# A change to a kernel

A Trainium2 kernel in raw Bass. Each change is traced through the code before it is run; then its result is given, and at the end why.

## The inputs

From the reference program:

~~~python
kernel_name = 'mk_flamingo_gated_d2_seqx_r8_2fed6c'
~~~

The reference program's inputs, by name, type and shape:

~~~text
x: float32 [8, 128, 256]
ctx_2048: float32 [8, 128, 256]
g_xattn: float32 [2]
g_ffn: float32 [2]
L0_xattn_ssm_kernel: float32 [16, 256]
L0_xattn_D: float32 [16]
L0_ffn_w_gate: float32 [256, 8]
L0_ffn_w_gate_up: float32 [8, 256, 256]
L0_ffn_w_down: float32 [8, 128, 256]
L0_ffn_w_sh_gate_up: float32 [256, 1024]
L0_ffn_w_sh_down: float32 [512, 256]
L1_ffn_w_router: float32 [256, 32]
L1_ffn_corr_bias: float32 [32]
L1_ffn_gate_w: float32 [32, 256, 176]
L1_ffn_up_w: float32 [32, 256, 176]
L1_ffn_down_w: float32 [32, 176, 256]
L1_ffn_sh_gate_w: float32 [256, 352]
L1_ffn_sh_up_w: float32 [256, 352]
L1_ffn_sh_down_w: float32 [352, 256]
~~~

## The kernel

This version passes the check below. Parts that the changes do not touch are left out, as marked.

~~~python
from contextlib import ExitStack
import numpy as np
import concourse.bass as bass
from concourse import mybir
from concourse.alu_op_type import AluOpType as ALU
F32 = mybir.dt.float32
F32R = mybir.dt.float32r
BF16 = mybir.dt.bfloat16
U32 = mybir.dt.uint32
ACT = mybir.ActivationFunctionType
AX = mybir.AxisListType
P = 128
B, S, D = 8, 128, 256
T = B * S
KT = D // P
HALF = 512
NHALF = T // HALF
HB = HALF // S
A_HEADS, A_HD = 16, 8
C_HEADS, C_HD = 16, 16
TH = P // C_HD
HQ = 4
NQ = C_HEADS // HQ
TOEP = 4
EPS = 1e-5
# ... lines 26 to 28 left out
EXPERTS = [8, 32]
TOPK = [2, 6]
GROUPS, GSIZE, TOPG = 8, 4, 4
HID = [128, 176]
SHARED = [4, 3]
ROUTED = [E * M // P for E, M in zip(EXPERTS, HID)]
NT = [s + r for s, r in zip(SHARED, ROUTED)]
CHUNK = 16
GU = 2 * KT * P
WCOLS = GU + D
def build(nc, a, out):
    with ExitStack() as ctx:
# ... lines 41 to 44 left out
        X = sb("X", [P, B, D])
        xh = sb("xh", [P, B, D])
        xT_hi = sb("xT_hi", [P, KT, T], F32R)
        xT_lo = sb("xT_lo", [P, KT, T], F32R)
        ident = sb("ident", [P, P])
        ident_bf = sb("ident_bf", [P, P], BF16)
        gates = sb("gates", [P, 4])
        tgates = sb("tgates", [P, 4])
        bnst = sb("bnst", [P, B, 6])
        mv = sb("mv", [P, B, 2])
        rstd = sb("rstd", [P, B])
        nt1 = sb("nt1", [P, B])
        nt2 = sb("nt2", [P, B])
        magic = sb("magic", [P, B], U32)
# ... lines 59 to 63 left out
        w_raw = sb("w_raw", [P, 2, WCOLS])
        bias1 = sb("bias1", [P, EXPERTS[1]])
        wr = [sb(f"wr{n}", [P, KT, EXPERTS[n]]) for n in range(2)]
        h_hi = [sb(f"h_hi{k}", [P, T], F32R) for k in range(2)]
        h_lo = [sb(f"h_lo{k}", [P, T], F32R) for k in range(2)]
        w_hi = [sb(f"w_hi{k}", [P, WCOLS], F32R) for k in range(2)]
        w_lo = [sb(f"w_lo{k}", [P, WCOLS], F32R) for k in range(2)]
        ARENA = 15 * 1024
        arena = sb("arena", [P, ARENA])
        at = [0]
# ... lines 74 to 88 left out
        at[0] = 0
        sg = take(T)
        hh = take(T)
        cb = [take(T) for _ in range(2)]
# ... lines 93 to 98 stand in the diff
        scan = [counts[:, n, :, :] for n in range(2)]
        ties, picked = counts[:, 2, :, 0:EXPERTS[1]], counts[:, 3, :, 0:EXPERTS[1]]
# ... lines 101 to 104 left out
        at[0] = 0
        Sm = [take(HQ, S) for _ in range(2)]
# ... lines 107 to 112 stand in the diff
        rC = [take(C_HEADS) for _ in range(2)]
        psum = ctx.enter_context(nc.psum_tensor("psum", [P, 8, HALF], F32))
        bank = [psum[:, k, :] for k in range(8)]
        in_x = [sem(f"in_x{h}") for h in range(NHALF)]
# ... lines 117 to 119 left out
        in_toep = [sem(f"in_toep{k}") for k in range(TOEP)]
        pool_const, pool_kbd0, pool_v1 = sem("pool_const"), sem("pool_kbd0"), sem("pool_v1")
        dve_step = sem("dve_step")
        act_gates = sem("act_gates")
        norm_ready = sem("norm_ready")
        xt_ready = sem("xt_ready")
        xt_out = sem("xt_out")
        xlo_ready = sem("xlo_ready")
        kv_ready, conv_done, prod_ready, conv_out = (sem(n) for n in
            ("kv_ready", "conv_done", "prod_ready", "conv_out"))
# ... lines 130 to 136 stand in the diff
        c_in = [[sem(f"c_in{n}_{k}") for k in range(2)] for n in range(2)]
        (xr_ready, q_T, q_out, s_ready, mx_ready, sm_ready, exp_done, pt_ready, pt_out, pv_ready, o_out) = (
            sem(n) for n in ("xr_ready", "q_T", "q_out", "s_ready", "mx_ready", "sm_ready", "exp_done",
                             "pt_ready", "pt_out", "pv_ready", "o_out"))
        c_stats = sem("c_stats")
        out_done = sem("out_done")
        comb_dram = [nc.dram_tensor("comb_rows0", (EXPERTS[0], T), F32, kind="Internal").ap(),
                     nc.dram_tensor("comb_rows1", (ROUTED[1] * P // CHUNK, T), F32, kind="Internal").ap()]
# ... lines 145 to 152 stand in the diff
            sp.dma_start(lag_rows[:, P:], a["lags"]).then_inc(in_lags, 16)
            sp.dma_start(skip[:], a["skip"].unsqueeze(1)).then_inc(in_lags, 16)
            sp.dma_start(kT, a["ctx_T_rev"]).then_inc(in_kT, 16)
            sp.wait_ge(lags_ready, 2)
            sp.dma_start(lag_dram, lag_rows[:]).then_inc(lags_out, 16)
            sp.wait_ge(lags_out, 16)
# ... lines 159 to 163 left out
            with sp.Fori(1, A_HEADS // TOEP) as i:
                for k in range(TOEP):
                    sp.wait_ge(conv_done, TOEP * i + (k + 1 - TOEP))
                    load_toep(TOEP * i + k, k)
            sp.wait_ge(pool_kbd0, 1)
            for h in range(TH):
                rows = slice(h * C_HD, (h + 1) * C_HD)
                for t in range(KT):
                    sp.dma_start(KBD[rows, :, t, h, :], a["ctx_T"][t, rows]).then_inc(in_kbd, 16)
# ... lines 173 to 179 stand in the diff
                        src = comb_dram[0][r].unsqueeze(0).broadcast_to([P, T])
                        sp.dma_start(cb[k], src).then_inc(c_in[n][k], 16)
                    else:
                        c = P // CHUNK
                        src = comb_dram[1][bass.ds(r * c, c), :].unsqueeze(1).broadcast_to([c, CHUNK, T])
                        sp.dma_start(cb[k], src).then_inc(c_in[n][k], 16)
# ... lines 186 to 201 left out
                with sp.Fori(0, routed_pairs[n] - 1) as i:
                    for k in range(2):
                        t = 2 * i + (SHARED[n] + k)
                        weights(t, (SHARED[n] + k) % 2)
# ... lines 206 to 212 stand in the diff
            for q in range(B // 2):
                sp.wait_ge(x_new, 8 + q + 1)
                sp.dma_start(out[2 * q:2 * q + 2].rearrange("b s d -> s b d"), X[:, 2 * q:2 * q + 2, :]).then_inc(out_done, 16)
            sp.wait_ge(out_done, 16 * (B // 2))
        @block.gpsimd
        def _(pool):
# ... lines 219 to 240 left out
            pool.affine_select(out=cmask[:], in_=cmask[:], compare_op=ALU.is_ge, fill=MASK,
                               base=0, pattern=[[0, HQ], [-1, S]], channel_multiplier=1).then_inc(pool_const, 1)
# ... lines 243 to 254 stand in the diff
                act.dma_start(wr[n][:], a[f"wr{n}"]).then_inc(in_small, 16)
            act.dma_start(bias1[:], a["bias1"].unsqueeze(0).broadcast_to([P, EXPERTS[1]])).then_inc(in_small, 16)
            act.dma_start(V[:], a["ctx_v"]).then_inc(in_V, 16)
            act.wait_ge(in_gates, 16)
            act.activation(tgates[:], gates[:], ACT.Tanh).then_inc(act_gates, 1)
# ... lines 260 to 304 stand in the diff
                for t in range(3, S0):
                    step(t, t % 2)
# ... lines 307 to 309 left out
                step(N - 2, N % 2)
                step(N - 1, (N - 1) % 2, last=True)
                for h in range(NHALF):
# ... lines 313 to 318 stand in the diff
                act.copy(qc[k], bank[6][:, 0:D].rearrange("p (t s) -> p t s", t=KT)).then_inc(q_out, 1)
            def exponentials(b, k, j):
                act.wait_ge(sm_ready, NQ * b + (j + 1))
                act.activation(Pm[k][j], Sm[j % 2], ACT.Exp, scale=C_HD ** -0.5).then_inc(exp_done, 1)
            def attend(b, k, last=False, ahead=True):
                for j in range(NQ):
                    act.wait_ge(pt_ready, NQ * b + (j + 1))
                    act.copy(PTs[j % 2], bank[4 + j % 2].rearrange("p (h s) -> p h s", h=HQ)).then_inc(pt_out, 1)
                    if not last:
                        exponentials(b + 1, 1 - k, j)
                    if j == 1 and ahead:
                        queries(b + 2, k)
# ... lines 331 to 334 left out
            attend(0, 0)
            with act.Fori(0, 2) as i:
# ... lines 337 to 342 stand in the diff
        @block.vector
        def _(dve):
            class Chain:
                def __init__(self):
                    self.n = 0
                def add(self, ins):
                    ins.then_inc(dve_step, 1)
                    self.n += 1
                def wait(self):
                    dve.wait_ge(dve_step, self.n)
                def link(self, ins):
                    self.add(ins)
                    self.wait()
# ... lines 356 to 376 stand in the diff
            q3 = qT.rearrange("p t (b s) -> p (t b) s", b=B)
            def weigh(h, k, first=False):
# ... lines 379 to 383 left out
                dve.tensor_tensor(prod[k], y, q, ALU.mult).then_inc(prod_ready, 1)
            def reduce(h, k):
                dve.wait_ge(prod_ready, h + 1)
                dve.tensor_reduce(oA[:, :, bass.ds(h * A_HD, A_HD)], prod[k], AX.X, ALU.add).then_inc(conv_out, 1)
            dve.memset(lag_rows[:, 0:P], 0.0).then_inc(lags_ready, 1)
            dve.wait_ge(in_lags, 32)
            dve.tensor_tensor(lag_rows[:, P:P + 1], lag_rows[:, P:P + 1], skip[:], ALU.add).then_inc(lags_ready, 1)
            for b in range(B):
# ... lines 392 to 400 stand in the diff
            reduce(0, 0)
            with dve.Fori(0, A_HEADS // 2 - 1) as i:
                for k in range(2):
# ... lines 404 to 420 stand in the diff
                chain.wait()
                kth = top8[:, :, K - 1:K].broadcast_to([P, B, E])
                above, tied = picked[:, :, 0:E], ties[:, :, 0:E]
                chain.add(dve.tensor_tensor(above, v, kth, ALU.is_gt))
                chain.add(dve.tensor_tensor(tied, v, kth, ALU.is_equal))
                chain.wait()
                chain.add(dve.tensor_reduce(rs[0], above, AX.X, ALU.add))
                cur, shift = 0, 1
                first = scan[0][:, :, 16:16 + E]
                chain.add(dve.tensor_copy(first, tied))
                chain.wait()
                chain.add(dve.tensor_scalar(rs[1], rs[0], -1.0, float(K), ALU.mult, ALU.add))
                while shift < E:
                    link(dve.tensor_tensor(scan[1 - cur][:, :, 16:16 + E], scan[cur][:, :, 16:16 + E],
                                           scan[cur][:, :, 16 - shift:16 - shift + E], ALU.add))
                    cur, shift = 1 - cur, 2 * shift
                link(dve.tensor_tensor(scan[1 - cur][:, :, 16:16 + E], scan[cur][:, :, 16:16 + E], over(rs[1], E), ALU.is_le))
# ... lines 438 to 444 stand in the diff
            def route0(q):
                E, K = EXPERTS[0], TOPK[0]
                e, p, sel, c = (rt[k][:, :, 0:E] for k in (1, 2, 3, 4))
# ... lines 448 to 456 left out
            def groups1(q):
                E = EXPERTS[1]
# ... lines 459 to 480 left out
                link(dve.tensor_tensor(s4, s4, over(gm, GSIZE), ALU.mult))
                link(dve.tensor_tensor(s4, s4, over(fill, GSIZE), ALU.add))
            def route1(q):
# ... lines 484 to 489 stand in the diff
                    dve.wait_ge(q["whi_gu"], t + 1)
                    dve.tensor_tensor(w_lo[k][:, :GU], w_raw[:, k, :GU], w_hi[k][:, :GU].bitcast(F32),
                                      ALU.subtract).then_inc(q["wlo_gu"], 1)
                def step(t, k, r=None, last=False):
                    if not last:
                        split_gu(t + 1, 1 - k)
                    dve.wait_ge(q["whi_d"], t + 1)
# ... lines 497 to 537 stand in the diff
                with dve.Fori(0, routed_pairs[n] - 1) as i:
                    for k in range(2):
# ... lines 540 to 556 stand in the diff
            def less_maximum(b, j, first=False):
                scores = bank[j].rearrange("p (h s) -> p h s", h=HQ)
                dve.wait_ge(s_ready, NQ * b + (j + 1))
                dve.tensor_reduce(mx[j % 2], scores, AX.X, ALU.max).then_inc(mx_ready, 1)
                dve.wait_ge(mx_ready, NQ * b + (j + 1))
                if not (first and j < 2):
                    dve.wait_ge(exp_done, NQ * b + (j - 1))
                dve.tensor_tensor(Sm[j % 2], scores, over(mx[j % 2], S), ALU.subtract).then_inc(sm_ready, 1)
            def add_heads(b):
# ... lines 566 to 569 left out
                dve.tensor_scalar(rC[1], rC[0], tgates[:, 1:2], None, ALU.mult).then_inc(o_out, 1)
                dve.wait_ge(o_out, 4 * b + 2)
                dve.tensor_tensor(oC, o[:, :, 0:C_HD], over(rC[1], C_HD), ALU.mult).then_inc(o_out, 1)
                dve.wait_ge(o_out, 4 * b + 3)
                xb = X[:, bass.ds(b, 1), :].rearrange("p o d -> p (o d)")
# ... lines 575 to 586 stand in the diff
                for j in range(NQ):
                    if not last:
# ... lines 589 to 618 stand in the diff
                pe.wait_ge(in_toep[slot], landed)
                if not first:
                    pe.wait_ge(prod_ready, h - 1)
                near, far = toep[slot][:, 0:P], toep[slot][:, P:D]
                kv0, kv1 = (kv[k][:, t * B:(t + 1) * B].rearrange("p b j i -> p (b j i)") for t in range(KT))
# ... lines 624 to 633 stand in the diff
                for k in range(TOEP):
                    convolve(TOEP * i + k, k, 16 * i + 16)
            pe.wait_ge(conv_out, A_HEADS)
            for q in range(B // 2):
                for b in (2 * q, 2 * q + 1):
                    for t in range(KT):
                        c = (b % 2) * D + t * P
                        mm = pe.transpose(bank[q][:, c:c + P], oA[:, t * B + b, :], ident[:])
# ... lines 642 to 688 stand in the diff
                down(1, 1)
                pe.wait_ge(q["comb_ready"], 1)
                pe.wait_ge(q["silu_done"], 5)
                pe.wait_ge(q["h_done"], 5)
                for h in range(NHALF):
                    for b in range(h * HB, (h + 1) * HB):
                        c = (b - h * HB) * S
                        mm = pe.transpose(bank[h][0:E, c:c + S], comb[:, b, 0:E], ident[:])
                    mm.then_inc(q["comb_T"], 1)
                pe.wait_ge(q["comb_copied"], 2)
                for t in range(3, S0):
                    gate_up(t, t % 2)
                    down(t - 1, (t - 1) % 2)
                with pe.Fori(0, routed_pairs[n] - 1) as i:
# ... lines 703 to 719 stand in the diff
                if not isinstance(b, int) or b > 0:
                    pe.wait_ge(q_out, b)
                for t in range(KT):
                    mm = pe.transpose(bank[6][:, t * S:(t + 1) * S], xr[k][:, t * P:(t + 1) * P], ident[:])
                mm.then_inc(q_T, 1)
# ... lines 725 to 731 stand in the diff
                pe.matmul(bank[j], qc[k][:, t, :], KBD[:, bass.ds(b, 1), t, h:h + HQ, :].rearrange("p o h s -> p (o h s)"),
                          start=False, stop=True).then_inc(s_ready, 1)
            def values(b, j, wait_out=True):
                pe.wait_ge(pt_out, NQ * b + (j + 1))
                if j == 0 and wait_out:
                    pe.wait_ge(o_out, 4 * b - 1)
                for h in range(HQ):
                    head = HQ * j + h
                    c = head * (C_HD + 1)
                    mm = pe.matmul(bank[7][:, c:c + C_HD + 1], PTs[j % 2][:, h, :],
# ... lines 742 to 744 left out
            def attend(b, k, first=False, last=False, ahead=True):
                for j in range(NQ):
                    if not last:
                        scores(b + 1, 1 - k, j)
                    pe.wait_ge(exp_done, NQ * b + (j + 1))
                    if not (first and j < 2):
                        pe.wait_ge(pt_out, NQ * b + (j - 1))
                    for h in range(HQ):
                        mm = pe.transpose(bank[4 + j % 2][:, h * S:(h + 1) * S], Pm[k][j][:, h, :], ident[:])
                    mm.then_inc(pt_ready, 1)
                    if j == 1 and ahead:
                        queries(b + 2, k)
                    if j > 0:
# ... lines 758 to 763 stand in the diff
            for b in range(2):
# ... lines 765 to 820 left out
~~~

## The check

Each version is built for the chip and then run in the instruction-level simulator with its race detector on. The run must end, and the outputs must be finite and agree with the reference within bounds. A version can fail by a data race, a semaphore race, a deadlock, NaN or inf, wrong values, a read of memory that it has not written, or a refusal by the build. The simulator fills memory that was never written with NaN and refuses most reads of bytes that still belong to an earlier tile.

## Change 1, to the kernel above

~~~diff
--- before.py
+++ after.py
@@ -93,6 +93,7 @@
         combT = take(T)
         yT = take(KT, T)
         xT = take(KT, T)
+        router_words = at[0]
         rt = [take(B, EXPERTS[1]) for _ in range(8)]
         half_words = take(5, B, 16 + EXPERTS[1]).rearrange("p n b e -> p (n b e)").bitcast(BF16)
         counts = half_words.rearrange("p (n b e) -> p n b e", n=10, b=B)
@@ -107,6 +108,7 @@
         Pm = [[take(HQ, S) for _ in range(NQ)] for _ in range(2)]
         PTs = [take(HQ, S) for _ in range(2)]
         qc = [take(KT, S) for _ in range(2)]
+        at[0] = router_words
         xr = [take(D) for _ in range(2)]
         mx = [take(HQ) for _ in range(2)]
         oC = take(C_HEADS, C_HD)
@@ -130,7 +132,7 @@
         oT_ready = sem("oT_ready")
         x_new = sem("x_new")
         names = ("logits", "logits_kept", "router_in", "router_act", "comb_ready", "comb_T", "comb_copied",
-                 "comb_out", "whi_gu", "whi_d", "wlo_gu", "wlo_d", "gu_done", "down_done", "silu_done",
+                 "comb_out", "whi_gu", "whi_d", "first_lo", "wlo_gu", "wlo_d", "gu_done", "down_done", "silu_done",
                  "sc_done", "h_done", "hhi_done", "hlo_done", "y_bank", "y_copied", "yT_ready", "x_full")
         L = [{name: sem(f"{name}{n}") for name in names} for n in range(2)]
         w_in = [[sem(f"w_in{n}_{k}") for k in range(2)] for n in range(2)]
@@ -145,8 +147,13 @@
         lag_dram = nc.dram_tensor("lag_rows_dram", (A_HEADS, P + D), F32, kind="Internal").ap()
         def over(ap, *shape):
             return ap.unsqueeze(len(ap.shape)).broadcast_to([*ap.shape, shape[0]])
-        XBANK = [[2, 3], [5, 6]]
+        XBANK = [[[5, 6], [7, 4]], [[2, 3], [5, 6]]]
+        LOGITS = [5, 4]
         routed_pairs = [ROUTED[n] // 2 for n in range(2)]
+        def turn(t, h):
+            return 2 * h + t + 1 if isinstance(t, int) and t < 2 else 2 * t + (h + 1)
+        def turn_before(t, h):
+            return turn(t - 1, h) if isinstance(t, int) else 2 * t + (h - 1)
         block = ctx.enter_context(nc.Block())
         @block.sync
         def _(sp):
@@ -173,7 +180,10 @@
             def expert_loads(n):
                 q, R = L[n], ROUTED[n]
                 def weights(t, k):
-                    sp.wait_ge(q["wlo_d"], t + 1)
+                    if isinstance(t, int) and t < 2:
+                        sp.wait_ge(q["first_lo"], 2 * t + 2)
+                    else:
+                        sp.wait_ge(q["wlo_d"], t - 1)
                     sp.dma_start(w_raw[:, k, :], a[f"w{n}"][t + 2]).then_inc(w_in[n][k], 16)
                 def combine(r, k):
                     if n == 0:
@@ -206,7 +216,7 @@
                         sp.wait_ge(q["sc_done"], 4 * i + 2 * (k + 1))
                         combine(2 * i + (k + 2), k)
             expert_loads(0)
-            sp.wait_ge(L[0]["wlo_d"], NT[0])
+            sp.wait_ge(L[0]["wlo_d"], NT[0] - 2)
             for k in range(2):
                 sp.dma_start(w_raw[:, k, :], a["w1"][k]).then_inc(w_in[1][k], 16)
             expert_loads(1)
@@ -243,12 +253,19 @@
             pool.memset(KBD[:], 0.0).then_inc(pool_kbd0, 1)
             pool.wait_ge(in_V, 16)
             pool.memset(V[:, :, :, C_HD:], 1.0).then_inc(pool_v1, 1)
+            for q in L:
+                for t in range(2):
+                    for cols, high in ((slice(0, GU), q["whi_gu"]), (slice(GU, WCOLS), q["whi_d"])):
+                        pool.wait_ge(high, t + 1)
+                        pool.tensor_tensor(w_lo[t][:, cols], w_raw[:, t, cols], w_hi[t][:, cols].bitcast(F32),
+                                           ALU.subtract).then_inc(q["first_lo"], 1)
         @block.scalar
         def _(act):
             for h in range(NHALF):
                 act.dma_start(X[:, h * HB:(h + 1) * HB, :],
                               a["x"][h * HB:(h + 1) * HB].rearrange("b s d -> s b d")).then_inc(in_x[h], 16)
             act.dma_start(gates[:], a["gates"].unsqueeze(0).broadcast_to([P, 4])).then_inc(in_gates, 16)
+            act.wait_ge(in_toep[1], 16)
             for k in range(2):
                 act.dma_start(w_raw[:, k, :], a["w0"][k]).then_inc(w_in[0][k], 16)
             for n in range(2):
@@ -260,45 +277,63 @@
             for n, (h, t) in enumerate((h, t) for h in range(2) for t in range(KT)):
                 act.wait_ge(xt_ready, n + 1)
                 act.copy(qT[:, t, h * HALF:(h + 1) * HALF], bank[2 * t + h]).then_inc(xt_out, 1)
+            def first_high(n):
+                for t in range(2):
+                    act.wait_ge(w_in[n][t], 16)
+                    act.copy(w_hi[t][:, :GU], w_raw[:, t, :GU]).then_inc(L[n]["whi_gu"], 1)
+                    act.copy(w_hi[t][:, GU:], w_raw[:, t, GU:]).then_inc(L[n]["whi_d"], 1)
             def experts(n, transposed):
                 q, S0, N = L[n], SHARED[n], NT[n]
                 def split_gu(t, k, landed=None):
                     act.wait_ge(w_in[n][k], 16 * (t // 2 + 1) if landed is None else landed)
-                    if not (isinstance(t, int) and t < 2):
-                        act.wait_ge(q["gu_done"], 2 * t - 2)
+                    act.wait_ge(q["gu_done"], turn(0, 1) if isinstance(t, int) and t == 2 else 2 * t - 2)
                     act.copy(w_hi[k][:, :GU], w_raw[:, k, :GU]).then_inc(q["whi_gu"], 1)
+                def silu(t, h):
+                    act.wait_ge(q["gu_done"], turn(t, h))
+                    act.activation(sg[:, h * HALF:(h + 1) * HALF], bank[2 * h], ACT.Silu).then_inc(q["silu_done"], 1)
+                def high(t, k, h):
+                    cols = slice(h * HALF, (h + 1) * HALF)
+                    act.wait_ge(q["h_done"], turn(t, h))
+                    act.copy(h_hi[k][:, cols], hh[:, cols]).then_inc(q["hhi_done"], 1)
                 def step(t, k, landed=None, last=False):
                     if not last:
                         split_gu(t + 1, 1 - k, landed)
-                    if not (isinstance(t, int) and t < 2):
-                        act.wait_ge(q["down_done"], t - 1)
+                    act.wait_ge(q["down_done"], t - 1)
                     act.copy(w_hi[k][:, GU:], w_raw[:, k, GU:]).then_inc(q["whi_d"], 1)
                     for h in range(NHALF):
-                        act.wait_ge(q["gu_done"], 2 * t + (h + 1))
-                        act.activation(sg[:, h * HALF:(h + 1) * HALF], bank[2 * h], ACT.Silu).then_inc(q["silu_done"], 1)
+                        silu(t, h)
                     for h in range(NHALF):
-                        cols = slice(h * HALF, (h + 1) * HALF)
-                        act.wait_ge(q["h_done"], 2 * t + (h + 1))
-                        act.copy(h_hi[k][:, cols], hh[:, cols]).then_inc(q["hhi_done"], 1)
-                split_gu(0, 0)
-                for h in range(NHALF):
-                    cols = slice(h * HALF, (h + 1) * HALF)
+                        high(t, k, h)
+                def x_high(h):
                     for t in range(KT):
                         act.wait_ge(xt_ready, 4 * transposed + KT * h + t + 1)
-                        act.copy(xT[:, t, cols], bank[XBANK[h][t]]).then_inc(q["x_full"], 1)
+                        act.copy(xT_hi[:, t, h * HALF:(h + 1) * HALF], bank[XBANK[n][h][t]]).then_inc(xt_out, 1)
+                def x_whole(h):
                     for t in range(KT):
-                        act.wait_ge(q["x_full"], KT * h + t + 1)
-                        act.copy(xT_hi[:, t, cols], xT[:, t, cols]).then_inc(xt_out, 1)
+                        act.wait_ge(xlo_ready, 4 * (transposed - 1) + KT * h + t + 1)
+                        act.copy(xT[:, t, h * HALF:(h + 1) * HALF], bank[XBANK[n][h][t]]).then_inc(q["x_full"], 1)
+                x_high(0)
+                x_whole(0)
+                silu(0, 0)
+                high(0, 0, 0)
+                silu(1, 0)
+                x_high(1)
+                x_whole(1)
+                high(1, 1, 0)
+                silu(0, 1)
+                high(0, 0, 1)
                 E = EXPERTS[n]
                 if n == 0:
                     act.wait_ge(q["router_in"], 1)
                     act.activation(rt[1][:, :, 0:E], rt[0][:, :, 0:E], ACT.Exp).then_inc(q["router_act"], 1)
                 else:
                     act.wait_ge(q["logits"], 1)
-                    act.activation(rt[1][:, :, 0:E], bank[4][:, 0:B * E].rearrange("p (b e) -> p b e", b=B),
+                    act.activation(rt[1][:, :, 0:E], bank[LOGITS[n]][:, 0:B * E].rearrange("p (b e) -> p b e", b=B),
                                    ACT.Sigmoid).then_inc(q["logits_kept"], 1)
-                for t in range(3):
-                    step(t, t % 2)
+                silu(1, 1)
+                high(1, 1, 1)
+                split_gu(2, 0)
+                step(2, 0)
                 for h in range(NHALF):
                     act.wait_ge(q["comb_T"], h + 1)
                     act.copy(combT[0:E, h * HALF:(h + 1) * HALF], bank[h][0:E, :]).then_inc(q["comb_copied"], 1)
@@ -313,6 +348,7 @@
                     for t in range(KT):
                         act.wait_ge(q["y_bank"], KT * h + t + 1)
                         act.copy(yT[:, t, h * HALF:(h + 1) * HALF], bank[4 + 2 * t + h]).then_inc(q["y_copied"], 1)
+            first_high(0)
             experts(0, 1)
             def queries(b, k):
                 act.wait_ge(q_T, b + 1)
@@ -337,6 +373,7 @@
                 for k in range(2):
                     attend(2 * i + (1 + k), (1 + k) % 2)
             attend(5, 1)
+            first_high(1)
             attend(6, 0, ahead=False)
             attend(7, 1, last=True, ahead=False)
             experts(1, 2)
@@ -356,21 +393,34 @@
             chain = Chain()
             link = chain.link
             link(dve.memset(magic[:], RSQRT_MAGIC + 1))
-            def statistics():
-                for b in range(B):
-                    chain.add(dve.bn_aggr(mv[:, b, :], bnst[:, b, :]))
+            STEPS = 13
+            def statistics_step(h, m):
+                half = slice(h * HB, (h + 1) * HB)
+                y, v, t = rstd[:, half], nt2[:, half], nt1[:, half]
                 chain.wait()
-                link(dve.tensor_scalar(nt2[:], mv[:, :, 1], EPS, None, ALU.add))
-                link(dve.tensor_scalar(nt1[:].bitcast(U32), nt2[:].bitcast(U32), 1, 0xFFFFFFFF,
-                                       ALU.logical_shift_right, ALU.bitwise_xor))
-                link(dve.tensor_tensor(rstd[:].bitcast(U32), nt1[:].bitcast(U32), magic[:], ALU.add))
-                for _ in range(3):
-                    link(dve.scalar_tensor_tensor(out=nt1[:], in0=rstd[:], scalar=-0.5, in1=rstd[:], op0=ALU.mult, op1=ALU.mult))
-                    link(dve.tensor_tensor(nt1[:], nt1[:], nt2[:], ALU.mult))
-                    link(dve.scalar_tensor_tensor(out=rstd[:], in0=nt1[:], scalar=1.5, in1=rstd[:], op0=ALU.add, op1=ALU.mult))
+                if m == 0:
+                    for b in range(h * HB, (h + 1) * HB):
+                        chain.add(dve.bn_aggr(mv[:, b, :], bnst[:, b, :]))
+                elif m == 1:
+                    chain.add(dve.tensor_scalar(v, mv[:, half, 1], EPS, None, ALU.add))
+                elif m == 2:
+                    chain.add(dve.tensor_scalar(t.bitcast(U32), v.bitcast(U32), 1, 0xFFFFFFFF,
+                                                ALU.logical_shift_right, ALU.bitwise_xor))
+                elif m == 3:
+                    chain.add(dve.tensor_tensor(y.bitcast(U32), t.bitcast(U32), magic[:, half], ALU.add))
+                elif m % 3 == 1:
+                    chain.add(dve.scalar_tensor_tensor(out=t, in0=y, scalar=-0.5, in1=y, op0=ALU.mult, op1=ALU.mult))
+                elif m % 3 == 2:
+                    chain.add(dve.tensor_tensor(t, t, v, ALU.mult))
+                else:
+                    chain.add(dve.scalar_tensor_tensor(out=y, in0=t, scalar=1.5, in1=y, op0=ALU.add, op1=ALU.mult))
+            def statistics(h, first=0, last=STEPS):
+                for m in range(first, last):
+                    statistics_step(h, m)
             def batch_statistics(b):
                 chain.add(dve.bn_stats(bnst[:, b, :], X[:, b, :]))
             def norm_rows(b0, b1):
+                chain.wait()
                 for b in range(b0, b1):
                     dve.tensor_scalar(xh[:, b, :], X[:, b, :], mv[:, b, 0:1], rstd[:, b:b + 1],
                                       ALU.subtract, ALU.mult).then_inc(norm_ready, 1)
@@ -392,9 +442,9 @@
                 if b % HB == 0:
                     dve.wait_ge(in_x[b // HB], 16)
                 batch_statistics(b)
-            chain.wait()
-            statistics()
-            norm_rows(0, B)
+                if b % HB == HB - 1:
+                    statistics(b // HB)
+                    norm_rows(b + 1 - HB, b + 1)
             dve.wait_ge(xt_out, 4)
             for k in range(2):
                 weigh(k, k, first=True)
@@ -404,17 +454,15 @@
                     weigh(2 * i + (2 + k), k)
                     reduce(2 * i + (1 + k), 1 - k)
             reduce(A_HEADS - 1, 1)
-            def add_banks(ready, gate, before):
-                for q in range(B // 2):
-                    dve.wait_ge(ready, q + 1)
-                    rows = X[:, 2 * q:2 * q + 2, :].rearrange("p b d -> p (b d)")
-                    dve.scalar_tensor_tensor(out=rows, in0=bank[q], scalar=tgates[:, gate:gate + 1], in1=rows,
-                                             op0=ALU.mult, op1=ALU.add).then_inc(x_new, 1)
-                    if before < 8:
-                        dve.wait_ge(x_new, before + q + 1)
-                        for b in (2 * q, 2 * q + 1):
-                            batch_statistics(b)
-                chain.wait()
+            def add_pair(q, ready, gate, before):
+                dve.wait_ge(ready, q + 1)
+                rows = X[:, 2 * q:2 * q + 2, :].rearrange("p b d -> p (b d)")
+                dve.scalar_tensor_tensor(out=rows, in0=bank[q], scalar=tgates[:, gate:gate + 1], in1=rows,
+                                         op0=ALU.mult, op1=ALU.add).then_inc(x_new, 1)
+                if before < 8:
+                    dve.wait_ge(x_new, before + q + 1)
+                    for b in (2 * q, 2 * q + 1):
+                        batch_statistics(b)
             def top_mask(v, E, K, sel):
                 for b in range(B):
                     chain.add(dve.max(out=top8[:, b, :], in_=v[:, b, :]))
@@ -438,7 +486,7 @@
                 link(dve.tensor_tensor(tied, tied, scan[1 - cur][:, :, 16:16 + E], ALU.mult))
                 link(dve.tensor_tensor(sel, above, tied, ALU.add))
             def softmax_in(q, E):
-                logits = bank[4][:, 0:B * E].rearrange("p (b e) -> p b e", b=B)
+                logits = bank[LOGITS[0]][:, 0:B * E].rearrange("p (b e) -> p b e", b=B)
                 dve.wait_ge(q["logits"], 1)
                 link(dve.tensor_reduce(rs[0], logits, AX.X, ALU.max))
                 dve.tensor_tensor(rt[0][:, :, 0:E], logits, over(rs[0], E), ALU.subtract).then_inc(q["router_in"], 1)
@@ -484,6 +532,31 @@
                 score, sfc, sel = rt[1], rt[2], rt[3]
                 top_mask(sfc, EXPERTS[1], TOPK[1], sel)
                 dve.tensor_tensor(comb, score, sel, ALU.mult).then_inc(q["comb_ready"], 1)
+            def low(n, transposed, h):
+                for t in range(KT):
+                    cols = slice(h * HALF, (h + 1) * HALF)
+                    dve.wait_ge(xt_out, 4 * transposed + KT * h + t + 1)
+                    dve.tensor_tensor(xT_lo[:, t, cols], bank[XBANK[n][h][t]], xT_hi[:, t, cols].bitcast(F32),
+                                      ALU.subtract).then_inc(xlo_ready, 1)
+            def hidden(n, t, h, r=None):
+                q, cols = L[n], slice(h * HALF, (h + 1) * HALF)
+                dve.wait_ge(q["silu_done"], turn(t, h))
+                if not isinstance(t, int) or t > 0:
+                    dve.wait_ge(q["hlo_done"], turn_before(t, h))
+                if r is None:
+                    dve.tensor_tensor(hh[:, cols], sg[:, cols], bank[2 * h + 1], ALU.mult).then_inc(q["h_done"], 1)
+                else:
+                    index, slot, landed = r
+                    if h == 0:
+                        dve.wait_ge(c_in[n][slot], landed)
+                    dve.tensor_tensor(hh[:, cols], sg[:, cols], cb[slot][:, cols], ALU.mult).then_inc(q["sc_done"], 1)
+                    dve.wait_ge(q["sc_done"], 2 * index + (h + 1))
+                    dve.tensor_tensor(hh[:, cols], hh[:, cols], bank[2 * h + 1], ALU.mult).then_inc(q["h_done"], 1)
+            def hidden_low(n, t, k, h):
+                q, cols = L[n], slice(h * HALF, (h + 1) * HALF)
+                dve.wait_ge(q["hhi_done"], turn(t, h))
+                dve.tensor_tensor(h_lo[k][:, cols], hh[:, cols], h_hi[k][:, cols].bitcast(F32),
+                                  ALU.subtract).then_inc(q["hlo_done"], 1)
             def experts(n, transposed):
                 q, S0, N = L[n], SHARED[n], NT[n]
                 def split_gu(t, k):
@@ -497,41 +570,22 @@
                     dve.tensor_tensor(w_lo[k][:, GU:], w_raw[:, k, GU:], w_hi[k][:, GU:].bitcast(F32),
                                       ALU.subtract).then_inc(q["wlo_d"], 1)
                     for h in range(NHALF):
-                        cols = slice(h * HALF, (h + 1) * HALF)
-                        dve.wait_ge(q["silu_done"], 2 * t + (h + 1))
-                        if not isinstance(t, int) or t > 0:
-                            dve.wait_ge(q["hlo_done"], 2 * t + (h - 1))
-                        if r is None:
-                            dve.tensor_tensor(hh[:, cols], sg[:, cols], bank[2 * h + 1], ALU.mult).then_inc(q["h_done"], 1)
-                        else:
-                            index, slot, landed = r
-                            if h == 0:
-                                dve.wait_ge(c_in[n][slot], landed)
-                            dve.tensor_tensor(hh[:, cols], sg[:, cols], cb[slot][:, cols], ALU.mult).then_inc(q["sc_done"], 1)
-                            dve.wait_ge(q["sc_done"], 2 * index + (h + 1))
-                            dve.tensor_tensor(hh[:, cols], hh[:, cols], bank[2 * h + 1], ALU.mult).then_inc(q["h_done"], 1)
+                        hidden(n, t, h, r)
                     for h in range(NHALF):
-                        cols = slice(h * HALF, (h + 1) * HALF)
-                        dve.wait_ge(q["hhi_done"], 2 * t + (h + 1))
-                        dve.tensor_tensor(h_lo[k][:, cols], hh[:, cols], h_hi[k][:, cols].bitcast(F32),
-                                          ALU.subtract).then_inc(q["hlo_done"], 1)
-                def low(h):
-                    for t in range(KT):
-                        cols = slice(h * HALF, (h + 1) * HALF)
-                        dve.wait_ge(xt_out, 4 * transposed + KT * h + t + 1)
-                        dve.tensor_tensor(xT_lo[:, t, cols], xT[:, t, cols], xT_hi[:, t, cols].bitcast(F32),
-                                          ALU.subtract).then_inc(xlo_ready, 1)
-                statistics()
-                norm_rows(0, 6)
-                low(0)
-                norm_rows(6, B)
-                low(1)
+                        hidden_low(n, t, k, h)
+                hidden_low(n, 0, 0, 0)
+                low(n, transposed, 1)
+                hidden(n, 1, 0)
+                hidden_low(n, 1, 1, 0)
+                hidden(n, 0, 1)
+                hidden_low(n, 0, 0, 1)
                 if n == 0:
                     softmax_in(q, EXPERTS[0])
                 else:
                     groups1(q)
-                step(0, 0)
-                step(1, 1)
+                hidden(n, 1, 1)
+                hidden_low(n, 1, 1, 1)
+                split_gu(2, 0)
                 (route0 if n == 0 else route1)(q)
                 for t in range(2, S0):
                     step(t, t % 2)
@@ -540,17 +594,22 @@
                         step(2 * i + (S0 + k), (S0 + k) % 2, (2 * i + k, k, 16 * i + 16))
                 for k in range(2):
                     step(N - 2 + k, (N + k) % 2, (ROUTED[n] - 2 + k, k, 16 * routed_pairs[n]), last=k == 1)
-            def split_first(n):
-                dve.wait_ge(L[n]["whi_gu"], 1)
-                dve.tensor_tensor(w_lo[0][:, :GU], w_raw[:, 0, :GU], w_hi[0][:, :GU].bitcast(F32),
-                                  ALU.subtract).then_inc(L[n]["wlo_gu"], 1)
-            split_first(0)
-            for c in counts[:, 0, :, 0:16], counts[:, 1, :, 0:16]:
-                chain.add(dve.memset(c, 0.0))
+            def clear_counts():
+                for c in counts[:, 0, :, 0:16], counts[:, 1, :, 0:16]:
+                    chain.add(dve.memset(c, 0.0))
+            clear_counts()
             dve.wait_ge(act_gates, 1)
-            add_banks(oT_ready, 0, 0)
+            add_pair(0, oT_ready, 0, 0)
+            add_pair(1, oT_ready, 0, 0)
+            statistics(0)
+            norm_rows(0, HB)
+            add_pair(2, oT_ready, 0, 0)
+            low(0, 1, 0)
+            add_pair(3, oT_ready, 0, 0)
+            statistics(1)
+            norm_rows(HB, B)
+            hidden(0, 0, 0)
             experts(0, 1)
-            add_banks(L[0]["yT_ready"], 2, 4)
             def normed(b, k):
                 dve.tensor_scalar(xr[k], X[:, bass.ds(b, 1), :].rearrange("p o d -> p (o d)"), mv[:, bass.ds(b, 1), 0:1].rearrange("p o c -> p (o c)"), rstd[:, bass.ds(b, 1)],
                                   ALU.subtract, ALU.mult).then_inc(xr_ready, 1)
@@ -575,12 +634,18 @@
                 dve.tensor_tensor(xb, xb, oC.rearrange("p h c -> p (h c)"), ALU.add).then_inc(o_out, 1)
                 dve.wait_ge(o_out, 4 * b + 4)
                 dve.bn_stats(bnst[:, bass.ds(b, 1), :].rearrange("p o c -> p (o c)"), xb).then_inc(c_stats, 1)
-            statistics()
+            y0 = L[0]["yT_ready"]
+            add_pair(0, y0, 2, 4)
+            add_pair(1, y0, 2, 4)
+            statistics(0)
+            chain.wait()
             for b in range(2):
                 normed(b, b)
-            for j in range(NQ):
-                less_maximum(0, j, first=True)
-            def attend(b, k, first=False, last=False, ahead=True):
+            for q in range(2):
+                add_pair(2 + q, y0, 2, 4)
+                for j in (2 * q, 2 * q + 1):
+                    less_maximum(0, j, first=True)
+            def attend(b, k, first=False, last=False, ahead=True, half=None, steps=()):
                 if ahead:
                     dve.wait_ge(q_out, b + 1)
                     normed(b + 2, k)
@@ -589,30 +654,38 @@
                         less_maximum(b + 1, j)
                     if j == 0 and not first:
                         add_heads(b - 1)
-            attend(0, 0, first=True)
+                    for m in steps[j * len(steps) // NQ:(j + 1) * len(steps) // NQ]:
+                        statistics_step(half, m)
+            attend(0, 0, first=True, half=1, steps=range(STEPS))
+            chain.wait()
             with dve.Fori(0, 2) as i:
                 for k in range(2):
                     attend(2 * i + (1 + k), (1 + k) % 2)
-            attend(5, 1)
-            attend(6, 0, ahead=False)
+            dve.wait_ge(c_stats, HB)
+            attend(5, 1, half=0, steps=range(7))
+            attend(6, 0, ahead=False, half=0, steps=range(7, STEPS))
+            norm_rows(0, HB)
+            clear_counts()
             attend(7, 1, last=True, ahead=False)
-            split_first(1)
-            for c in counts[:, 0, :, 0:16], counts[:, 1, :, 0:16]:
-                chain.add(dve.memset(c, 0.0))
+            low(1, 2, 0)
             add_heads(7)
             dve.wait_ge(c_stats, B)
+            statistics(1, 0, 5)
+            hidden(1, 0, 0)
+            statistics(1, 5)
+            norm_rows(HB, B)
             experts(1, 2)
-            add_banks(L[1]["yT_ready"], 3, 8)
+            for q in range(B // 2):
+                add_pair(q, L[1]["yT_ready"], 3, 8)
         @block.tensor
         def _(pe):
-            def transpose_norm(n, banks):
-                for h in range(NHALF):
-                    for t in range(KT):
-                        for b in range(h * HB, (h + 1) * HB):
-                            pe.wait_ge(norm_ready, B * n + b + 1)
-                            c = (b - h * HB) * S
-                            mm = pe.transpose(bank[banks[h][t]][:, c:c + S], xh[:, b, t * P:(t + 1) * P], ident[:])
-                        mm.then_inc(xt_ready, 1)
+            def transpose_norm(n, h, banks):
+                for t in range(KT):
+                    for b in range(h * HB, (h + 1) * HB):
+                        pe.wait_ge(norm_ready, B * n + b + 1)
+                        c = (b - h * HB) * S
+                        mm = pe.transpose(bank[banks[t]][:, c:c + S], xh[:, b, t * P:(t + 1) * P], ident[:])
+                    mm.then_inc(xt_ready, 1)
             def convolve(h, slot, landed, first=False):
                 k = slot % 2
                 pe.wait_ge(kv_ready, h + 1)
@@ -624,10 +697,11 @@
                 pe.matmul(bank[4 + 2 * k], near, kv0, start=True, stop=True)
                 pe.matmul(bank[5 + 2 * k], far, kv0, start=True, stop=False)
                 pe.matmul(bank[5 + 2 * k], near, kv1, start=False, stop=True).then_inc(conv_done, 1)
-            for k in range(2):
-                convolve(k, k, 16, first=True)
+            convolve(0, 0, 16, first=True)
             pe.wait_ge(pool_const, 2)
-            transpose_norm(0, [[0, 2], [1, 3]])
+            for h in range(NHALF):
+                transpose_norm(0, h, [h, 2 + h])
+            convolve(1, 1, 16, first=True)
             for k in range(2, TOEP):
                 convolve(k, k, 16)
             with pe.Fori(1, A_HEADS // TOEP) as i:
@@ -642,47 +716,64 @@
                 mm.then_inc(oT_ready, 1)
             def experts(n, norm, transposed):
                 q, S0, N, E = L[n], SHARED[n], NT[n], EXPERTS[n]
-                transpose_norm(norm, XBANK)
-                def gate_up(t, k, first=False):
-                    pe.wait_ge(q["wlo_gu"], t + 1)
+                def gate_up_half(t, k, h):
+                    x = slice(h * HALF, (h + 1) * HALF)
+                    for g in range(2):
+                        m = 0
+                        for c in range(KT):
+                            w = slice((g * KT + c) * P, (g * KT + c + 1) * P)
+                            for wp, xp in ((w_hi[k], xT_hi), (w_hi[k], xT_lo), (w_lo[k], xT_hi)):
+                                mm = pe.matmul(bank[2 * h + g], wp[:, w], xp[:, c, x], start=m == 0, stop=m == 3 * KT - 1)
+                                m += 1
+                    mm.then_inc(q["gu_done"], 1)
+                def left(t, h):
+                    pe.wait_ge(q["silu_done"], turn_before(t, h))
+                    pe.wait_ge(q["h_done"], turn_before(t, h))
+                def gate_up(t, k):
+                    pe.wait_ge(q["wlo_gu"], t - 1)
                     for h in range(NHALF):
-                        if first:
-                            pe.wait_ge(xlo_ready, 4 * (transposed - 1) + KT * (h + 1))
-                        else:
-                            pe.wait_ge(q["silu_done"], 2 * t + (h - 1))
-                            pe.wait_ge(q["h_done"], 2 * t + (h - 1))
-                        x = slice(h * HALF, (h + 1) * HALF)
-                        for g in range(2):
-                            m = 0
-                            for c in range(KT):
-                                w = slice((g * KT + c) * P, (g * KT + c + 1) * P)
-                                for wp, xp in ((w_hi[k], xT_hi), (w_hi[k], xT_lo), (w_lo[k], xT_hi)):
-                                    mm = pe.matmul(bank[2 * h + g], wp[:, w], xp[:, c, x], start=m == 0, stop=m == 3 * KT - 1)
-                                    m += 1
-                        mm.then_inc(q["gu_done"], 1)
-                def down(t, k, first=False, last=False):
-                    pe.wait_ge(q["wlo_d"], t + 1)
+                        left(t, h)
+                        gate_up_half(t, k, h)
+                def down_half(t, k, h, first=False, last=False):
+                    pe.wait_ge(q["hlo_done"], turn(t, h))
+                    x = slice(h * HALF, (h + 1) * HALF)
+                    for c in range(KT):
+                        w = slice(GU + c * P, GU + (c + 1) * P)
+                        for m, (wp, hp) in enumerate(((w_hi[k], h_hi[k]), (w_hi[k], h_lo[k]), (w_lo[k], h_hi[k]))):
+                            mm = pe.matmul(bank[4 + 2 * c + h], wp[:, w], hp[:, x], start=first and m == 0,
+                                           stop=last and m == 2, skip_group_check=True)
+                        if last:
+                            mm.then_inc(q["y_bank"], 1)
+                    return mm
+                def down(t, k, first=False):
+                    if isinstance(t, int) and t < 2:
+                        pe.wait_ge(q["first_lo"], 2 * t + 2)
+                    else:
+                        pe.wait_ge(q["wlo_d"], t - 1)
                     for h in range(NHALF):
-                        pe.wait_ge(q["hlo_done"], 2 * t + (h + 1))
-                        x = slice(h * HALF, (h + 1) * HALF)
+                        mm = down_half(t, k, h, first)
+                    mm.then_inc(q["down_done"], 1)
+                def logits(h):
+                    pe.wait_ge(q["x_full"], KT * (h + 1))
+                    for b in range(h * HB, (h + 1) * HB):
                         for c in range(KT):
-                            w = slice(GU + c * P, GU + (c + 1) * P)
-                            for m, (wp, hp) in enumerate(((w_hi[k], h_hi[k]), (w_hi[k], h_lo[k]), (w_lo[k], h_hi[k]))):
-                                mm = pe.matmul(bank[4 + 2 * c + h], wp[:, w], hp[:, x], start=first and m == 0,
-                                               stop=last and m == 2, skip_group_check=True)
-                            if last:
-                                mm.then_inc(q["y_bank"], 1)
-                    if not last:
-                        mm.then_inc(q["down_done"], 1)
+                            mm = pe.matmul(bank[LOGITS[n]][:, b * E:(b + 1) * E], xT[:, c, b * S:(b + 1) * S], wr[n][:, c, :],
+                                           start=c == 0, stop=c == KT - 1)
+                    return mm
+                pe.wait_ge(q["first_lo"], 1)
+                pe.wait_ge(xlo_ready, 4 * (transposed - 1) + KT)
+                gate_up_half(0, 0, 0)
                 pe.wait_ge(in_small, 48)
-                for b in range(B):
-                    pe.wait_ge(q["x_full"], KT * (b // HB + 1))
-                    for c in range(KT):
-                        mm = pe.matmul(bank[4][:, b * E:(b + 1) * E], xT[:, c, b * S:(b + 1) * S], wr[n][:, c, :],
-                                       start=c == 0, stop=c == KT - 1)
-                mm.then_inc(q["logits"], 1)
-                gate_up(0, 0, first=True)
-                gate_up(1, 1)
+                logits(0)
+                pe.wait_ge(q["first_lo"], 3)
+                left(1, 0)
+                gate_up_half(1, 1, 0)
+                transpose_norm(norm, 1, XBANK[n][1])
+                pe.wait_ge(xlo_ready, 4 * transposed)
+                gate_up_half(0, 0, 1)
+                logits(1).then_inc(q["logits"], 1)
+                left(1, 1)
+                gate_up_half(1, 1, 1)
                 pe.wait_ge(q["router_in" if n == 0 else "logits_kept"], 1)
                 down(0, 0, first=True)
                 gate_up(2, 0)
@@ -703,17 +794,25 @@
                     for k in range(2):
                         gate_up(2 * i + (S0 + k), (S0 + k) % 2)
                         down(2 * i + (S0 + k - 1), (S0 + k - 1) % 2)
-                for t in range(N - 2, N):
-                    gate_up(t, t % 2)
-                    down(t - 1, (t - 1) % 2)
-                down(N - 1, (N - 1) % 2, last=True)
-                for p in range(B // 2):
-                    pe.wait_ge(q["y_copied"], KT * (2 * p // HB + 1))
-                    for b in (2 * p, 2 * p + 1):
-                        for t in range(KT):
-                            c = (b % 2) * D + t * P
-                            mm = pe.transpose(bank[p][:, c:c + P], yT[:, t, b * S:(b + 1) * S], ident[:])
-                    mm.then_inc(q["yT_ready"], 1)
+                def to_rows(h):
+                    pe.wait_ge(q["y_copied"], KT * (h + 1))
+                    for p in range(h * HB // 2, (h + 1) * HB // 2):
+                        for b in (2 * p, 2 * p + 1):
+                            for t in range(KT):
+                                c = (b % 2) * D + t * P
+                                mm = pe.transpose(bank[p][:, c:c + P], yT[:, t, b * S:(b + 1) * S], ident[:])
+                        mm.then_inc(q["yT_ready"], 1)
+                gate_up(N - 2, N % 2)
+                down(N - 3, (N - 3) % 2)
+                gate_up(N - 1, (N - 1) % 2)
+                pe.wait_ge(q["wlo_d"], N - 2)
+                for h in range(NHALF):
+                    down_half(N - 2, N % 2, h)
+                    if h == 1:
+                        to_rows(0)
+                    down_half(N - 1, (N - 1) % 2, h, last=True)
+                to_rows(1)
+            transpose_norm(1, 0, XBANK[0][0])
             experts(0, 1, 1)
             def queries(b, k):
                 pe.wait_ge(xr_ready, b + 1)
@@ -725,7 +824,9 @@
             def scores(b, k, j, first=False):
                 if j == 0:
                     pe.wait_ge(q_out, b + 1)
-                if not first:
+                if first:
+                    pe.wait_ge(x_new, 4 + j + 1)
+                else:
                     pe.wait_ge(sm_ready, NQ * b + (j + 1 - NQ))
                 t, h = j // (NQ // KT), HQ * (j % (NQ // KT))
                 pe.matmul(bank[j], ident_bf[:], cmask[:].rearrange("p h s -> p (h s)"), start=True, stop=False)
@@ -758,6 +859,8 @@
                         values(b, j - 1, wait_out=not first)
                     elif not first:
                         values(b - 1, NQ - 1)
+                    if last and j == 2:
+                        transpose_norm(2, 0, XBANK[1][0])
             pe.wait_ge(pool_v1, 1)
             pe.wait_ge(pool_const, 6)
             pe.wait_ge(in_kbd, 16 * TH * KT)
~~~

### Trace

1. Hunks in order.
 - Arena: `router_words` is saved after `xT`; xr, mx, oC, rC start there.
 - New semaphore `first_lo` per layer.
 - `XBANK` is per layer; `LOGITS = [5, 4]`; `turn` and `turn_before` give counts.
 - SP: `weights` waits on `first_lo` or `wlo_d` t-1; layer 1 loads wait `wlo_d` NT[0]-2.
 - Pool: low parts of w_lo[0], w_lo[1] for tiles 0 and 1. ACT: wait on `in_toep[1]`, `first_high`, reordered start of experts.
 - DVE: statistics by half, `add_pair`, `low`, `hidden`, `hidden_low`, interleaved steps.
 - PE: `transpose_norm` by half, half-wise gate/up and down, `to_rows`, `scores` waiting on x_new, a transpose inside attend(7).

2. Arena in fp32 words: sg 0, hh 1024, cb 2048, combT 4096, yT 5120, xT 7168, router_words 9216. rt takes 2048 to 11264, and the counts 1920 more to 13184, under 15360. Attention: Sm 0, Pm 1024, PTs 5120, qc 6144 to 6656; then xr 9216, mx 9728, oC 9736, rC to 10024. Does the early `clear_counts()` before attend(7) hit live attention data? Counts start at 11264, above 10024. The early `normed(b, b)` no longer touches yT, which PE may still be reading; it lands on rt[0] and rt[1], whose layer 0 uses precede. In layer 1 the Sigmoid writes rt[1], which is xr[1]; its PE reader, queries(7), precedes the logits that ACT waits for.

3. Turn values: (0,0)=1, (1,0)=2, (0,1)=3, (1,1)=4, (2,0)=5. PE issues gate halves in that order, and ACT's silu and high and DVE's hidden and hidden_low follow it. `split_gu(2)` waits gu_done 3, the last gate read of w_hi[0]. t=3 waits 4. `left(2,h)` waits 2 and 4. The counts agree.

4. Weights. `first_high` gives whi_gu=2 and whi_d=2; tile 2 gives 3, which DVE awaits as t+1. DVE's first wlo_gu and wlo_d are 1 at t=2, matching PE's t-1. Pool's `first_lo` goes gu0=1, d0=2, gu1=3, d1=4. PE waits 1 and 3 for gates, 2 and 4 for downs; SP waits 2 and 4 before overwriting w_raw. Layer 1: wlo_d totals NT[0]-2, the awaited value. `first_high(1)` overwrites w_hi after attend(5), so layer 0's matmuls are over, and Pool writes w_lo only after w_hi. Pool operands are all SBUF, so its lack of PSUM access, as the Trainium skill page on PSUM states, is no obstacle.

5. Layer 0 PSUM. Norm half 0 goes to banks 5 and 6, after `conv_out` 16. gate half 0 writes banks 0 and 1: can add_pair(0), (1) still be reading? PE waits xlo_ready 2, and `low(0, 1, 0)` follows both on DVE. Logits go to bank 5, read by x_high, low and x_whole; x_full 2 covers all three. Half 1 goes to 7 and 4. gate half 1 into 2 and 3 waits xlo_ready 4, after add_pair(3). down(0) overwrites 4 to 7 after `router_in`, x_full 4 and hlo_done. ACT and DVE on one bank: x_whole waits xlo_ready per t, and low waits xt_out per t, so they alternate.

6. Layer 1. norm half 0 goes into banks 2 and 3 within attend(7), j==2. The last score readers are less_maximum(7,2) and (7,3) in DVE's attend(6); `norm_rows(0, HB)` comes later and PE waits norm_ready 17 to 20. Gate half 1 reuses 2 and 3 after xlo_ready 8 and x_full 2. Logits bank 4 and half 1 banks 5 and 6 were attention transposes that ACT copied earlier. Bank 7 is read by add_heads(7), before hidden_low on DVE, and down waits hlo_done. Each reuse has its wait.

7. Could the new startup form a cycle? Layer 0: DVE low(0) needs x_high(0), which needs only norm half 0. ACT high(0,0,0) needs hidden(0,0,0), after add_pair(3), all from oT_ready. silu(1,0) needs gu_done 2, needing h_done 1. x_high(1) then lets DVE low(1) run, then hidden(1,0) allows high(1,1,0). Logits(1) needs x_full 4, already issued by ACT before high(1,1,0). softmax precedes hidden(1,1), and ACT Exp precedes silu(1,1), in matching order. In layer 1, DVE low(1,2,0) precedes add_heads(7), but ACT's attend(7) and PE need only add_heads(6), o_out 27, issued at j==0. No cycle.

8. Tail. down_done counts downs 0 to N-3, so N-2; ACT's step(N-1) waits N-2. PE waits wlo_d N-2 before down_half(N-2): DVE issues that part in step(N-1) before hidden and needs only whi_d. `to_rows(0)` writes banks 0 and 1 after hlo_done of (N-1,0), so silu and hidden have read them. y_bank order h then c matches banks 4, 6, then 5, 7. to_rows(1) writes 2 and 3 after y_copied 4, which follows hlo_done of (N-1,1).

9. Attention start. scores j waits x_new 5+j, so add_pair(j) has read bank j. DVE runs add_pair(2), less_maximum 0 and 1, add_pair(3), less_maximum 2 and 3; scores 0 and 1 need only 5 and 6. Less_maximum 2 waits exp_done 1, which ACT reaches from sm_ready 1. No stall.

10. Statistics by half. Slices of 13 steps: 0, 3, 6, 9, 13, complete. Half 1 in attend(0) reads bnst 4 to 7, written by add_pair(2), (3); `chain.wait()` precedes the loop, and normed(4) comes in attend(2). Half 0 in attend(5) waits c_stats 4; normed(7) there uses half 1 values. `norm_rows` begins with chain.wait. Each step waits for the previous one, as needed since the Trainium skill page on VectorE warns that its drain does not make a same-engine read-after-write safe.

11. Convolution start. Banks h and 2+h match ACT's `bank[2 * t + h]`. convolve(1) needs none of the transposes. ACT's wait on in_toep[1] at 16 is met by the first load; the second to that slot follows conv_done. What aliases w_hi[1] or w_lo early, in lines 59 to 63 and 74 to 88, is not printed; the printed w_hi and w_lo have their own buffers.

12. The riskiest access is the early transpose into banks 2 and 3 during attend(7), closed by `pe.wait_ge(norm_ready, B * n + b + 1)`. The tail's reuse of banks 0 and 1 is closed by hlo_done. No printed line leaves an access open, so a pass is forecast, with left-out lines as the remaining doubt.

Verdict before the run: it passes the check (chance of passing: 83 in 100).

### Result

The version passed the check.

## Why change 1 passed

A near version failed with a data race:

~~~text
RaceCondition: Single-core race (core 0)
WRITE(arena) without proper synchronization with prior op READ(arena) which is PE instruction #562, but this WRITE is only synchronized with PE instructions through #554.
Prior Instruction I-2602 :  PE Matmult out=[dt.float32@psum_set+1152:[[4096, 128], [1, 128]]] in=[dt.float32@ident_set:[[128, 128], [1, 128]], dt.float32@arena_set+6656:[[15360, 128], [1, 128]]] start_tensor_calc=True stop_tensor_calc=True is_transpose=True tile_size=(128, 128) tile_position=(0, 0) 
[cut]
~~~

From that version to this one:

~~~diff
--- before.py
+++ after.py
@@ -109,6 +109,6 @@
         PTs = [take(HQ, S) for _ in range(2)]
         qc = [take(KT, S) for _ in range(2)]
+        at[0] = router_words
         xr = [take(D) for _ in range(2)]
-        at[0] = router_words
         mx = [take(HQ) for _ in range(2)]
         oC = take(C_HEADS, C_HD)
~~~

The change moves `normed(b, b)` for batches 0 and 1 ahead of the last two `add_pair` calls. DVE then writes `xr` after only `yT_ready` 2, while PE may still be running `to_rows(1)`, which reads `yT`. The line that keeps this right is `at[0] = router_words` placed before `xr`: `xr` lies at words 9216 to 9728, and `yT` at 5120 to 7168.

In the near version that line follows `xr`, so `xr[0]` starts at 6656, just after `qc`. The message names a PE transpose reading `arena_set+6656` into `psum_set+1152`. That is bank 2, column 128: p=2, b=4, t=1, whose input starts at 5120+1024+512 = 6656. The signalled transpose ending p=1 fits #554; six down matmuls and two transposes later comes #562. The message prints no write instruction, but `normed(0, 0)` into `xr[0]` is the likely one.

The kernel before the change also had `xr` at 6656. There `add_banks(L[0]["yT_ready"], 2, 4)` waited for all four pairs before `normed`. The rule, from the message and the code: a write into reused arena words must be ordered after every earlier read of them.

The trace in hindsight. The forecast was right. Step 2 decided it: it places `yT` at 5120, `xr` at 9216, and says the early `normed(b, b)` "no longer touches yT, which PE may still be reading". Recounted, that is the hazard the near version's message shows. Step 12 named another access, the early transpose into banks 2 and 3, as riskiest; its norm_ready wait does close that access. Step 2's offsets rest on the left-out body of `take`, and the message's 6656 agrees with them. Step 11 left early aliases in unprinted lines open; the pass settles that doubt for the simulator only, and a chip run is not run.

To carry over. When a change lets a consumer start after only some of the pairs have been signalled, recompute the arena word ranges of everything it now writes early, and compare them with the buffer the remaining pairs still read.
